# Gated grouped-query cross-attention and gated feed-forward over four batch groups

A Trainium2 kernel in raw Bass, and a series of changes to it. Each change is traced through the code, then its result is given.

The kernel walks four groups of four batch rows, three in a hardware loop and the last one unrolled. SP loads context, column tiles and row tiles into small raw buffers and stores the finished rows from x1 to out. Act copies raw tiles and matmul operands into a high part and dve subtracts it to get a low part, so that PE forms each fp32 product from three matmuls. PE writes scores, transposes, weighted values and projections into eight PSUM banks, while Pool zeroes the padded key and value buffers and normalises the probabilities. Hand-overs are ordered by counting semaphores whose thresholds inside a group are mostly a per-group total times g plus an offset.

## The inputs

The reference program's inputs, by name, type and shape:

~~~text
x: float32 [16, 128, 1024]
ctx_4096: float32 [16, 128, 1024]
g_xattn: float32 [1]
g_ffn: float32 [1]
L0_xattn_Wq: float32 [1024, 1024]
L0_xattn_Wk: float32 [1024, 256]
L0_xattn_Wv: float32 [1024, 256]
L0_xattn_Wo: float32 [1024, 1024]
L0_ffn_W_gate: float32 [2752, 1024]
L0_ffn_W_up: float32 [2752, 1024]
L0_ffn_W_down: float32 [1024, 2752]
~~~

## The kernel

This version passes the check below. Parts that the changes do not touch are left out, as marked.

~~~python
from contextlib import ExitStack
import concourse.bass as bass
from concourse import mybir
P = 128
BATCH, SEQ, D = 16, 128, 1024
HEADS, KV_HEADS, HD = 32, 8, 32
GQ = HEADS // KV_HEADS
F = 2752
EPS = 1e-5
SCALE = float(HD) ** -0.5
TOK = 512
NB = TOK // SEQ
NG = BATCH // NB
K8 = D // P
HALF = 512
NH = D // HALF
NQ = D // P
NKV = 2 * KV_HEADS * HD // P
FT = F // P
FR = F - FT * P
NC = NQ + NKV + 2 * FT + 1
WKV, WFF, WMIX = NQ, NQ + NKV, NC - 1
CS = 4
NO = D // P
NR = NO + FT + 1
RS = 4
UNITS = NB * NH * GQ
PAIRS = UNITS // 2
BLOCKS = 4
CHUNKS = (FT + 1) // 2
YN = NB * NH
LOOPS = 4
STEPS = UNITS + 3
F32 = mybir.dt.float32
F32R = mybir.dt.float32r
ACT = mybir.ActivationFunctionType
ALU = mybir.AluOpType
AX_X = mybir.AxisListType.X
def gated_cross_attention_ffn(nc, x, ctx_t, wc, wr, g_xattn, g_ffn, out):
    with ExitStack() as ctx:
        end = [(nc.sbuf_base + 31) // 32 * 32]
        def at(name, shape, dt, offset):
            return nc.alloc_sbuf_tensor_at(name, shape, dt, offset=offset)
        def sb(name, shape, dt=F32):
            size = 4
            for n in shape[1:]:
                size *= n
            offset = end[0]
            end[0] += (size + 31) // 32 * 32
            return at(name, shape, dt, offset), offset
# ... lines 51 to 93 left out
        ps = ctx.enter_context(nc.psum_tensor("ps", [P, 8, HALF], F32))
        def sem(name):
            return ctx.enter_context(nc.semaphore(name))
# ... lines 97 to 125 left out
        y_done = sem("y_done")
        passed = sem("passed")
        tg_ready = sem("tg_ready")
        kb_zero = sem("kb_zero")
# ... lines 130 to 145 left out
        def wcn(g, i, last):
            return g * NC + (NKV + i - (NKV if last and i >= WFF else 0))
        def used(g, i):
            return g * (NC - NKV) + (i + 1 - (NKV if i >= WFF else 0))
        def wc_arrived(g, i, last):
            per = (NC + 1) // 2 if i % 2 == 0 else NC // 2
            before = 2 + i // 2 - (NKV // 2 if last and i >= WFF else 0)
            return g * (16 * per) + 16 * (before + 1)
        def ct_arrived(G, b):
            return G * 32 + 16 * (b // 2 + 1)
        block = ctx.enter_context(nc.Block())
        @block.sync
        def _(sp):
            def load_wc(g, i, last, src=None):
                if not (isinstance(g, int) and g == -1):
                    sp.wait_ge(wc_lo, wcn(g, i, last) - (0 if i == 0 else 1))
                sp.dma_start(wc_raw[:, i % 2, :], wc[i] if src is None else src).then_inc(wc_in[i % 2], 16)
            def load_wr(g, i, src=None):
                if i > 0:
                    sp.wait_ge(wr_lo, g * NR + i)
                sp.dma_start(wr_raw[:, :], wr[i] if src is None else src).then_inc(wr_in, 16)
            def load_ct(G, b, src):
                if b >= 2:
                    sp.wait_ge(ct_lo, G * NB + (b - 1))
                sp.dma_start(ct_raw[:, b % 2, :], src).then_inc(ct_in[b % 2], 16)
            def body(g, last):
                for i in (4, 5):
                    load_wc(g, i, last)
                pos = [6, 7, 8, 9, 10, 11] if not last else [6, 7, 12, 13, 14, 15]
                for n, i in enumerate(pos):
                    load_wc(g, i, last)
                    if n < 4:
                        load_wr(g, n)
                load_wr(g, 4)
                if not last:
                    for i in (12, 13):
                        load_wc(g, i, last)
                sp.wait_ge(pv_done, g * PAIRS + PAIRS)
                if not last:
                    for b in range(2):
                        load_ct(g + 1, b, ctx_t[bass.ds(g * NB + (NB + b), 1), :, :].rearrange("o p n -> (o p) n"))
                src = x[g * NB:(g + 1) * NB] if last else x[bass.ds(g * NB, NB), :, :]
                sp.dma_start(x1[:, :, :], src.rearrange("t p n -> p t n")).then_inc(x1_in, 16)
                for i in (5, 6, 7):
                    load_wr(g, i)
                if not last:
                    for b in range(2, NB):
                        load_ct(g + 1, b, ctx_t[bass.ds(g * NB + (NB + b), 1), :, :].rearrange("o p n -> (o p) n"))
                load_wr(g, 8)
                if not last:
                    for i in (14, 15):
                        load_wc(g, i, last)
                    sp.wait_ge(kv_done, g * NB + 2 * NB)
                    src = x[bass.ds(g * NB + NB, NB), :, :]
                    sp.dma_start(xn[:, :, :], src.rearrange("t p n -> p t n")).then_inc(xn_in, 16)
                with sp.Fori(0, LOOPS) as i:
                    for c in range(4):
                        for n in (16 + 2 * c, 17 + 2 * c):
                            sp.wait_ge(wc_lo, wcn(g, n, last) - 1 + i * 8)
                            sp.dma_start(wc_raw[:, n % 2, :],
                                         wc[bass.ds(i * 8 + n, 1), :, :].rearrange("o p n -> (o p) n")
                                         ).then_inc(wc_in[n % 2], 16)
                        n = 9 + c
                        sp.wait_ge(wr_lo, g * NR + n + i * 4)
                        sp.dma_start(wr_raw[:, :],
                                     wr[bass.ds(i * 4 + n, 1), :, :].rearrange("o p n -> (o p) n")
                                     ).then_inc(wr_in, 16)
                for f in range(4 * LOOPS, FT + 1):
                    for n in (16 + 2 * f, 17 + 2 * f):
                        if n < NC:
                            load_wc(g, n, last)
                        elif n > NC and not last:
                            load_wc(g + 1, n - NC - 1, False)
                    if 9 + f < NR:
                        load_wr(g, 9 + f)
                for t in range(NB):
                    sp.wait_ge(y_free, g * (CHUNKS * YN) + (4 + (CHUNKS - 1) * YN + 2 * t + 2))
                    dst = out[g * NB + t] if last else out[bass.ds(g * NB + t, 1), :, :].rearrange("o p n -> (o p) n")
                    sp.dma_start(dst, x1[:, t, :]).then_inc(stored, 16)
            sp.sem_inc(stored, 1)
            sp.dma_start(gates[:, 0:1], bass.AP(g_xattn.tensor, 0, [[0, P], [1, 1]])).then_inc(gates_in, 16)
            sp.dma_start(gates[:, 1:2], bass.AP(g_ffn.tensor, 0, [[0, P], [1, 1]])).then_inc(gates_in, 16)
            load_ct(0, 0, ctx_t[0])
            load_wc(-1, WKV, False)
            load_wc(-1, WKV + 1, False)
            load_ct(0, 1, ctx_t[1])
            sp.wait_ge(wc_lo, 1)
            sp.dma_start(wc_raw[:, 0, :], wc[WKV + 2]).then_inc(wc_in[0], 16)
            sp.wait_ge(wc_lo, 2)
            sp.dma_start(wc_raw[:, 1, :], wc[WKV + 3]).then_inc(wc_in[1], 16)
            sp.dma_start(x1[:, :, :], x[0:NB].rearrange("t p n -> p t n")).then_inc(xn_in, 16)
            load_ct(0, 2, ctx_t[2])
            load_ct(0, 3, ctx_t[3])
            load_wc(0, 0, False)
            sp.wait_ge(wc_lo, 4)
            sp.dma_start(wc_raw[:, 1, :], wc[1]).then_inc(wc_in[1], 16)
            for i in (2, 3):
                load_wc(0, i, False)
            with sp.Fori(0, NG - 1) as g:
                body(g, False)
            body(NG - 1, True)
            sp.wait_ge(stored, 16 * NB * NG + 1)
        @block.gpsimd
        def _(pool):
            nc.gpsimd.memset(mhalf[:, :], -0.5)
            nc.gpsimd.memset(ident[:, :], 0.0).then_inc(ident_zero, 1)
            pool.wait_ge(ident_zero, 1)
            nc.gpsimd.affine_select(out=ident[:, :], in_=ident[:, :], compare_op=ALU.not_equal, fill=1.0,
                                    base=0, pattern=[[-1, P]], channel_multiplier=1).then_inc(consts, 1)
            pool.wait_ge(consts, 1)
            def rsqrt(G, t, mv_ready, per, done, n):
                pool.wait_ge(mv_ready, G * NB + (t + 1))
                pool.sem_inc(passed, 1)
                nc.gpsimd.tensor_scalar(ve[:, t:t + 1], mv[:, t, 1:2], EPS, None, ALU.add).then_inc(ve_ready, 1)
                pool.wait_ge(ve_ready, per)
                nc.gpsimd.tensor_tensor(rstd[:, t:t + 1], ve[:, t:t + 1], mhalf[:, :], ALU.pow).then_inc(done, 1)
            def body(g, last):
                pool.wait_ge(xt1_done, g * 8 + 8)
                pool.wait_ge(ct_lo, g * NB + NB)
                pool.sem_inc(passed, 1)
                for buf in (kb_h, kb_l, vp_h, vp_l):
                    ins = nc.gpsimd.memset(buf[:, :, :].bitcast(F32) if buf in (kb_h, kb_l)
                                           else buf[:, :, :, :].bitcast(F32), 0.0)
                ins.then_inc(kb_zero, 1)
                for n in range(UNITS):
                    pool.wait_ge(inverted, g * UNITS + (n + 1))
                    p = pb[:, n % 4, :].rearrange("p (j k) -> p j k", j=4)
                    r = bass.AP(rinv, (n % 4) * 4, [[16, P], [1, 4], [0, P]])
                    nc.gpsimd.tensor_tensor(p, p, r, ALU.mult).then_inc(normed, 1)
                for t in range(NB):
                    rsqrt(g, t, mv2, g * (2 * NB) + (NB + t + 1), rs2, None)
                if not last:
                    for t in range(NB):
                        rsqrt(g + 1, t, mv1, g * (2 * NB) + (2 * NB + t + 1), rs1, None)
            for t in range(NB):
                rsqrt(0, t, mv1, t + 1, rs1, None)
            with pool.Fori(0, NG - 1) as g:
                body(g, False)
            body(NG - 1, True)
        @block.scalar
        def _(act):
            def copy(out, in_, scale=1.0):
                return nc.scalar.activation(out, in_, ACT.Copy, scale=scale)
            def split_wc(g, i, last, extra=0, arrived=None):
                act.wait_ge(wc_in[i % 2], wc_arrived(g, i, last) + extra)
                copy(wc_h[:, i % CS, :, :], wc_raw[:, i % 2, :].rearrange("p (k m) -> p k m", k=K8)).then_inc(wc_hi, 1)
            def split_wr(g, i, extra=0):
                act.wait_ge(wr_in, g * (16 * NR) + 16 * (i + 1) + extra)
                copy(wr_h[:, i % RS, :], wr_raw[:, :]).then_inc(wr_hi, 1)
            def split_ct(G, b):
                act.wait_ge(ct_in[b % 2], ct_arrived(G, b))
                if b >= 2:
                    act.wait_ge(kv_done, G * NB + (b - 1))
                copy(ct_h[:, b % 2, :, :], ct_raw[:, b % 2, :].rearrange("p (k m) -> p k m", k=K8)).then_inc(ct_hi, 1)
            def kv_out(G, b):
                act.wait_ge(kv_done, G * NB + (b + 1))
                if b >= 2:
                    act.wait_ge(kt_done, G * NB + (b - 1))
                copy(kn[:, b % 2, :], ps[:, b % 2, 0:2 * P]).then_inc(k_nat, 1)
                copy(vc_h[:, b, :], ps[:, b % 2, 2 * P:4 * P]).then_inc(v_hi, 1)
            def kt_out(G, b):
                act.wait_ge(kt_done, G * NB + (b + 1))
                copy(kc_h[:, :, b * P:(b + 1) * P],
                     ps[:, 2 + b % 2, 0:2 * P].rearrange("p (a m) -> p a m", a=2)).then_inc(k_hi, 1)
            def xt_out(G, t, h, done, hi, bank):
                act.wait_ge(done, G * 8 + (2 * t + h + 1))
                copy(xt_h[:, 4 * h:4 * h + 4, t * P:(t + 1) * P],
                     ps[:, bank, :].rearrange("p (k m) -> p k m", k=4)).then_inc(hi, 1)
            def q_out(g, i):
                act.wait_ge(wc_used, used(g, i))
                copy(qo_h[:, i, :], ps[:, 6 + i % 2, :], SCALE).then_inc(q_hi, 1)
            def pt_out(g, n):
                m, gi = n // 2, n % 2
                act.wait_ge(pt_done, g * UNITS + (n + 1))
                if m >= 2:
                    act.wait_ge(pv_done, g * PAIRS + (m - 1))
                copy(pt_h[:, m % 2, :, gi * P:(gi + 1) * P],
                     ps[:, 3 + n % 2, :].rearrange("p (j q) -> p j q", j=4)).then_inc(pt_hi, 1)
            def exps(g, n):
                act.wait_ge(maxed, g * UNITS + (n + 1))
                if n >= 4:
                    act.wait_ge(pt_done, g * UNITS + (n - 3))
                for j in range(4):
                    ins = nc.scalar.activation(pb[:, n % 4, j * P:(j + 1) * P], ps[:, n % 3, j * P:(j + 1) * P],
                                               ACT.Exp, bias=nmx[:, n % 4, j:j + 1],
                                               accum_out=psum_[:, n % 4, j:j + 1])
                ins.then_inc(exped, 1)
            def o_out(g, m):
                k, b = m // NB, m % NB
                act.wait_ge(pv_done, g * PAIRS + (m + 1))
                copy(qo_h[:, 2 * k:2 * k + 2, b * P:(b + 1) * P],
                     ps[:, 5, 0:2 * P].rearrange("p (g q) -> p g q", g=2)).then_inc(o_hi, 1)
            def hidden(g, f, fi, iw, last, splits, tail=False):
                s = f % 2
                rows = P if not tail else FR
                act.wait_ge(wc_used, used(g, iw[0]) + fi * 8)
                if tail:
                    act.wait_ge(up_free, g * (FT + 1) + (FT + 2))
                else:
                    act.wait_ge(up_free, g * (FT + 1) + (f + 1) + fi * 4)
                if tail:
                    nc.scalar.activation(sg[0:FR, s, :], ps[0:FR, 2, :], ACT.Silu)
                    copy(sg[0:FR, 0, :], ps[FR:P, 2, :]).then_inc(gate_free, 1)
                else:
                    nc.scalar.activation(sg[:, s, :], ps[:, 2 * s, :], ACT.Silu).then_inc(gate_free, 1)
                splits()
                act.wait_ge(up_free, g * (FT + 1) + (f + 3) + fi * 4)
                copy(h_h[0:rows, f % 4, :], hf[0:rows, s, :]).then_inc(h_hi, 1)
            def body(g, last):
                def split_next(i):
                    j = i + 4 if (not last or i < 4) else i + 8
                    split_wc(g, j, last)
                for i in (0, 1):
                    q_out(g, i)
                    split_next(i)
                act.wait_ge(stored, g * (16 * NB) + 1)
                for n in range(STEPS + 1):
                    if n >= 5 and n % 2 == 1:
                        o_out(g, (n - 5) // 2)
                    if 2 <= n < UNITS + 2:
                        pt_out(g, n - 2)
                    if n < UNITS:
                        exps(g, n)
                    k = n // 8
                    if n % 8 == 4 and k < 3:
                        q_out(g, 2 * k + 2)
                        split_next(2 * k + 2)
                    if n % 8 == 7 and k < 3:
                        q_out(g, 2 * k + 3)
                        split_next(2 * k + 3)
                    if n in (2, 6, 10, 14):
                        split_wr(g, n // 4)
                for e in range(4):
                    act.wait_ge(o_first, g * 4 + (e + 1))
                    split_wr(g, 4 + e)
                    if e < 2 and not last:
                        split_ct(g + 1, e)
                G = g + 1
                if not last:
                    kv_out(G, 0)
                    split_ct(G, 2)
# ... lines 387 to 389 left out
                for t in range(NB):
                    for h in range(2):
                        if t == NB - 1 and h == 0 and not last:
                            for i in range(WFF, WFF + 4):
                                act.wait_ge(kv_done, g * NB + 2 * NB)
                                split_wc(g, i, last)
                            kt_out(G, 3)
                        xt_out(g, t, h, xt2_done, xt2_hi, 4 + 2 * (t % 2) + h)
                    if t < 2 and not last:
                        kv_out(G, t + 2)
                        kt_out(G, t + 1)
                with act.Fori(0, LOOPS) as i:
                    for c in range(4):
                        def splits(c=c):
                            split_wc(g, 16 + 2 * c, last, i * 64)
                            act.wait_ge(wc_used, used(g, 13 + 2 * c) + i * 8)
                            split_wc(g, 17 + 2 * c, last, i * 64)
                            split_wr(g, 8 + c, i * 64)
                        hidden(g, c, i, (WFF + 2 * c,), last, splits)
                for f in range(4 * LOOPS, FT + 1):
                    def splits(f=f):
                        for u in range(2):
                            n = 16 + 2 * f + u
                            if u and f < FT:
                                act.wait_ge(wc_used, used(g, 13 + 2 * f))
                            if n < NC:
                                split_wc(g, n, last)
                            elif n > NC and not last:
                                split_wc(g + 1, n - NC - 1, False)
                        split_wr(g, 8 + f)
                    hidden(g, f, 0, (WFF + 2 * f,), last, splits, tail=f == FT)
                if not last:
                    for t in range(NB):
                        for h in range(2):
                            xt_out(G, t, h, xt1_done, xt1_hi, (3, 0, 1, 2)[(2 * t + h) % 4])
            act.wait_ge(gates_in, 32)
            nc.scalar.activation(tg[:, :], gates[:, :], ACT.Tanh).then_inc(tg_ready, 1)
            act.wait_ge(tg_ready, 1)
            copy(tg[:, :], tg[:, :]).then_inc(gate_free, 2)
            split_ct(0, 0)
            for i in range(2):
                act.wait_ge(wc_in[i], 16)
                copy(wc_h[:, i, :, :], wc_raw[:, i, :].rearrange("p (k m) -> p k m", k=K8)).then_inc(wc_hi, 1)
            split_ct(0, 1)
            for i in range(2):
# ... lines 435 to 441 left out
            for t in range(NB):
                for h in range(2):
                    if t == NB - 1 and h == 0:
                        for i in range(4):
                            act.wait_ge(kv_done, NB)
                            split_wc(0, i, False)
                        kt_out(0, 3)
                    xt_out(0, t, h, xt1_done, xt1_hi, 4 + 2 * (t % 2) + h)
                if t < 2:
                    kv_out(0, t + 2)
                    kt_out(0, t + 1)
            with act.Fori(0, NG - 1) as g:
                body(g, False)
            body(NG - 1, True)
        @block.vector
        def _(dve):
            def minus(out, whole, hi):
                return nc.vector.tensor_tensor(out, whole, hi.bitcast(F32), ALU.subtract)
            def split_wc(g, i, last, extra=0):
                dve.wait_ge(wc_hi, wcn(g, i, last) + 1 + extra)
                minus(wc_l[:, i % CS, :, :], wc_raw[:, i % 2, :].rearrange("p (k m) -> p k m", k=K8),
                      wc_h[:, i % CS, :, :]).then_inc(wc_lo, 1)
            def split_wr(g, i, extra=0):
                dve.wait_ge(wr_hi, g * NR + (i + 1) + extra)
                minus(wr_l[:, i % RS, :], wr_raw[:, :], wr_h[:, i % RS, :]).then_inc(wr_lo, 1)
            def split_ct(G, b):
                dve.wait_ge(ct_hi, G * NB + (b + 1))
                minus(ct_l[:, b % 2, :, :], ct_raw[:, b % 2, :].rearrange("p (k m) -> p k m", k=K8),
                      ct_h[:, b % 2, :, :]).then_inc(ct_lo, 1)
            def v_out(G, b):
                dve.wait_ge(v_hi, G * NB + (b + 1))
                minus(vc_l[:, b, :], ps[:, b % 2, 2 * P:4 * P], vc_h[:, b, :]).then_inc(v_lo, 1)
            def k_out(G, b):
                dve.wait_ge(k_hi, G * NB + (b + 1))
                minus(kc_l[:, :, b * P:(b + 1) * P], ps[:, 2 + b % 2, 0:2 * P].rearrange("p (a m) -> p a m", a=2),
                      kc_h[:, :, b * P:(b + 1) * P]).then_inc(k_lo, 1)
            def xt_out(G, t, h, hi, lo, bank):
                dve.wait_ge(hi, G * 8 + (2 * t + h + 1))
                where = (slice(None), slice(4 * h, 4 * h + 4), slice(t * P, (t + 1) * P))
                minus(xt_l[where], ps[:, bank, :].rearrange("p (k m) -> p k m", k=4), xt_h[where]).then_inc(lo, 1)
            def q_out(g, i):
                dve.wait_ge(q_hi, g * NQ + (i + 1))
                nc.vector.scalar_tensor_tensor(qo_l[:, i, :], ps[:, 6 + i % 2, :], SCALE, qo_h[:, i, :].bitcast(F32),
                                               ALU.mult, ALU.subtract).then_inc(q_lo, 1)
            def build_kb(g, a, b):
                for kb, kc in ((kb_h, kc_h), (kb_l, kc_l)):
                    for j in range(4):
                        rows = slice(j * HD, (j + 1) * HD)
                        ins = nc.vector.tensor_copy(kb[rows, b, j * P:(j + 1) * P],
                                                    kc[rows, a, b * P:(b + 1) * P].bitcast(F32))
                ins.then_inc(kb_built, 1)
            def build_vp(g, m):
                a, b = m // NB // 2, m % NB
                for vp, vc in ((vp_h, vc_h), (vp_l, vc_l)):
                    dst = bass.AP(vp, (m % 2) * 4 * P, [[8 * P, P], [P + HD, 4], [1, HD]])
                    ins = nc.vector.tensor_copy(dst, vc[:, b, a * P:(a + 1) * P].rearrange("p (j d) -> p j d", j=4).bitcast(F32))
                ins.then_inc(vp_built, 1)
            def row_max(g, n):
                dve.wait_ge(s_done, g * UNITS + (n + 1))
                nc.vector.tensor_reduce(nmx[:, n % 4, :], ps[:, n % 3, :].rearrange("p (j k) -> p j k", j=4),
                                        AX_X, ALU.max, negate=True).then_inc(maxed, 1)
            def invert(g, n):
                dve.wait_ge(exped, g * UNITS + (n + 1))
                nc.vector.reciprocal(rinv[:, n % 4, :], psum_[:, n % 4, :]).then_inc(inverted, 1)
            def pt_out(g, n):
                m, gi = n // 2, n % 2
                dve.wait_ge(pt_hi, g * UNITS + (n + 1))
                where = (slice(None), m % 2, slice(None), slice(gi * P, (gi + 1) * P))
                minus(pt_l[where], ps[:, 3 + n % 2, :].rearrange("p (j q) -> p j q", j=4), pt_h[where]).then_inc(pt_lo, 1)
            def o_out(g, m):
                k, b = m // NB, m % NB
                dve.wait_ge(o_hi, g * PAIRS + (m + 1))
                where = (slice(None), slice(2 * k, 2 * k + 2), slice(b * P, (b + 1) * P))
                minus(qo_l[where], ps[:, 5, 0:2 * P].rearrange("p (g q) -> p g q", g=2), qo_h[where]).then_inc(o_lo, 1)
            def stats(G, t, src, counted, done):
                for h in range(2):
                    ins = nc.vector.bn_stats(st[:, t % 2, 6 * h:6 * h + 6], src[:, t, h * HALF:(h + 1) * HALF])
                ins.then_inc(counted, 1)
                dve.wait_ge(counted, G * NB + (t + 1))
                dve.sem_inc(passed, 1)
                nc.vector.bn_aggr(mv[:, t, :], st[:, t % 2, :]).then_inc(done, 1)
            def normalise(G, t, dst, src, rs, done):
                dve.wait_ge(rs, G * NB + (t + 1))
                nc.vector.tensor_scalar(dst, src, mv[:, t, 0:1], rstd[:, t:t + 1],
                                        ALU.subtract, ALU.mult).then_inc(done, 1)
            def hidden(g, f, fi, last, splits, tail=False):
                s = f % 2
                rows = P if not tail else FR
                dve.wait_ge(gate_free, g * (FT + 1) + (f + 3) + fi * 4)
                if tail:
                    nc.vector.tensor_tensor(hf[0:FR, s, :], sg[0:FR, s, :], sg[0:FR, 0, :], ALU.mult).then_inc(up_free, 1)
                else:
                    dve.wait_ge(wc_used, used(g, WFF + 1 + 2 * f) + fi * 8)
                    nc.vector.tensor_tensor(hf[:, s, :], sg[:, s, :], ps[:, 2 * s + 1, :], ALU.mult).then_inc(up_free, 1)
                splits()
                dve.wait_ge(h_hi, g * (FT + 1) + (f + 1) + fi * 4)
                minus(h_l[0:rows, f % 4, :], hf[0:rows, s, :], h_h[0:rows, f % 4, :]).then_inc(h_lo, 1)
            def add_y(g, c, fi):
                for idx in range(YN):
                    t, d = idx // NH, idx % NH
                    dve.wait_ge(y_done, g * (CHUNKS * YN) + (c * YN + idx + 1) + fi * (2 * YN))
                    place = x1[:, t, d * HALF:(d + 1) * HALF]
                    nc.vector.scalar_tensor_tensor(place, ps[:, 4 + idx % 4, :], tg[:, 1:2], place,
                                                   ALU.mult, ALU.add).then_inc(y_free, 1)
            def body(g, last):
                def split_next(i):
                    j = i + 4 if (not last or i < 4) else i + 8
                    split_wc(g, j, last)
# ... lines 550 to 559 left out
                for n in range(STEPS + 1):
# ... lines 561 to 569 left out
                    if n >= 11 and n % 2 == 1 and n <= 17:
                        b = (n - 11) // 2
                        dve.wait_ge(s_done, g * UNITS + (8 + 2 * b + 2))
                        build_kb(g, 1, b)
                    if n < UNITS:
# ... lines 575 to 588 left out
                G = g + 1
                dve.wait_ge(x1_in, g * 16 + 16)
                for t in range(NB):
# ... lines 592 to 598 left out
                    if t < 2:
                        normalise(g, t, xn2[:, t % 2, :], x1[:, t, :], rs2, xn2_ready)
                if not last:
                    v_out(G, 0)
                    split_ct(G, 2)
# ... lines 604 to 606 left out
                for t in range(NB):
                    for h in range(2):
                        if t == NB - 1 and h == 0 and not last:
                            for i in range(WFF, WFF + 4):
                                split_wc(g, i, last)
                            k_out(G, 3)
                        xt_out(g, t, h, xt2_hi, xt2_lo, 4 + 2 * (t % 2) + h)
                    if t < 2:
                        normalise(g, t + 2, xn2[:, t % 2, :], x1[:, t + 2, :], rs2, xn2_ready)
                        if not last:
                            v_out(G, t + 2)
                            k_out(G, t + 1)
                with dve.Fori(0, LOOPS) as i:
                    for c in range(4):
                        def splits(c=c):
                            split_wc(g, 16 + 2 * c, last, i * 8)
                            split_wc(g, 17 + 2 * c, last, i * 8)
                            split_wr(g, 8 + c, i * 4)
                        hidden(g, c, i, last, splits)
                    add_y(g, 0, i)
                    add_y(g, 1, i)
                for f in range(4 * LOOPS, FT + 1):
                    t = f - 4 * LOOPS
                    if t < NB and not last:
                        if t == 0:
                            dve.wait_ge(xn_in, g * 16 + 32)
                        stats(G, t, xn, st1, mv1)
                    def splits(f=f):
                        for u in range(2):
                            n = 16 + 2 * f + u
                            if n < NC:
                                split_wc(g, n, last)
                            elif n > NC and not last:
                                split_wc(g + 1, n - NC - 1, False)
                        split_wr(g, 8 + f)
                    hidden(g, f, 0, last, splits, tail=f == FT)
                    if t < NB and not last:
                        normalise(G, t, xn[:, t, :], xn[:, t, :], rs1, xn1_ready)
                    if t == 3:
                        add_y(g, 8, 0)
                        add_y(g, 9, 0)
                if not last:
                    for t in range(NB):
                        for h in range(2):
                            xt_out(G, t, h, xt1_hi, xt1_lo, (3, 0, 1, 2)[(2 * t + h) % 4])
                add_y(g, 10, 0)
            nc.vector.memset(st[:, 0, :], 0.0).then_inc(up_free, 2)
            nc.vector.memset(st[:, 1, :], 0.0).then_inc(y_free, 4)
            dve.wait_ge(up_free, 2)
            dve.wait_ge(y_free, 4)
# ... lines 657 to 676 left out
            for t in range(NB):
                for h in range(2):
                    if t == NB - 1 and h == 0:
                        for i in range(4):
                            split_wc(0, i, False)
# ... lines 682 to 690 left out
        def _(pe):
            def three(out, w_h, w_l, m_h, m_l, first, last):
                pe.matmul(out, w_h, m_h, start=first, stop=False)
                pe.matmul(out, w_h, m_l, start=False, stop=False)
                return pe.matmul(out, w_l, m_h, start=False, stop=last)
            def column_tile(out, i, ks):
                s = i % CS
                for k in ks:
                    ins = three(out, wc_h[:, s, k, :], wc_l[:, s, k, :], xt_h[:, k, :], xt_l[:, k, :],
                                k == 0, k == K8 - 1)
                return ins
            def q_tile(g, i, ks):
                if ks[0] == 0:
                    pe.wait_ge(wc_lo, wcn(g, i, False) + 1)
                    if i >= 2:
                        pe.wait_ge(q_lo, g * NQ + (i - 1))
                ins = column_tile(ps[:, 6 + i % 2, :], i, ks)
                if ks[-1] == K8 - 1:
                    ins.then_inc(wc_used, 1)
            def scores(g, n):
                k, b, gi = n // 8, n % 8 // 2, n % 2
                a, iq = k // 2, 2 * k + gi
                pe.wait_ge(q_lo, g * NQ + (iq + 1))
                pe.wait_ge(kb_built, g * (2 * NB) + (a * NB + b + 1))
                if n >= 3:
                    pe.wait_ge(exped, g * UNITS + (n - 2))
                toks = slice(b * P, (b + 1) * P)
                three(ps[:, n % 3, :], qo_h[:, iq, toks], qo_l[:, iq, toks], kb_h[:, b, :], kb_l[:, b, :],
                      True, True).then_inc(s_done, 1)
            def transpose_p(g, n):
                pe.wait_ge(normed, g * UNITS + (n + 1))
                if n >= 2:
                    pe.wait_ge(pt_lo, g * UNITS + (n - 1))
                for j in range(4):
                    ins = pe.transpose(ps[:, 3 + n % 2, j * P:(j + 1) * P], pb[:, n % 4, j * P:(j + 1) * P], ident[:, :])
                ins.then_inc(pt_done, 1)
            def weigh_values(g, m):
                pe.wait_ge(pt_lo, g * UNITS + (2 * m + 2))
                pe.wait_ge(vp_built, g * PAIRS + (m + 1))
                if m >= 1:
                    pe.wait_ge(o_lo, g * PAIRS + m)
                for j in range(4):
                    ins = three(ps[:, 5, 0:2 * P], vp_h[:, m % 2, j, :], vp_l[:, m % 2, j, :],
                                pt_h[:, m % 2, j, :], pt_l[:, m % 2, j, :], j == 0, j == 3)
                ins.then_inc(pv_done, 1)
            def o_part(e, t, d):
                toks, cols = slice(t * P, (t + 1) * P), slice(d * HALF, (d + 1) * HALF)
                return three(ps[:, 2 * t + d, :], qo_h[:, e, toks], qo_l[:, e, toks],
                             wr_h[:, e % RS, cols], wr_l[:, e % RS, cols], e == 0, e == NO - 1)
            def kv(G, b):
                pe.wait_ge(ct_lo, G * NB + (b + 1))
                if b >= 2:
                    pe.wait_ge(v_lo, G * NB + (b - 1))
                for k in range(K8):
                    ins = three(ps[:, b % 2, :].rearrange("p (s m) -> p s m", s=CS),
                                ct_h[:, b % 2, k, :], ct_l[:, b % 2, k, :], wc_h[:, :, k, :], wc_l[:, :, k, :],
                                k == 0, k == K8 - 1)
                ins.then_inc(kv_done, 1)
            def kt(G, b):
                pe.wait_ge(k_nat, G * NB + (b + 1))
                if b >= 2:
                    pe.wait_ge(k_lo, G * NB + (b - 1))
                for a in range(2):
                    ins = pe.transpose(ps[:, 2 + b % 2, a * P:(a + 1) * P], kn[:, b % 2, a * P:(a + 1) * P], ident[:, :])
                ins.then_inc(kt_done, 1)
            def xt(src, h, bank, done):
                for c in range(4):
                    k = 4 * h + c
                    ins = pe.transpose(ps[:, bank, c * P:(c + 1) * P], src[:, k * P:(k + 1) * P], ident[:, :])
                ins.then_inc(done, 1)
            def gate_up(g, f, fi, last):
                s = f % 2
                for u in range(2):
                    i = WFF + 2 * f + u
                    pe.wait_ge(wc_lo, wcn(g, i, last) + 1 + fi * 8)
                    pe.wait_ge(up_free if u else gate_free, g * (FT + 1) + (f + 1) + fi * 4)
                    column_tile(ps[:, 2 * s + u, :], i, range(K8)).then_inc(wc_used, 1)
            def down(g, c, fi):
                rows = [P, FR if c == CHUNKS - 1 else P]
                pe.wait_ge(wr_lo, g * NR + (NO + 2 * c + 2) + fi * 4)
                pe.wait_ge(h_lo, g * (FT + 1) + (2 * c + 2) + fi * 4)
                for idx in range(YN):
                    t, d = idx // NH, idx % NH
# ... lines 774 to 780 left out
            def body(g, last):
                pe.wait_ge(xt1_lo, g * 8 + 8)
                pe.wait_ge(y_free, g * (CHUNKS * YN) + 4)
                for i in (0, 1):
                    q_tile(g, i, range(K8))
                for n in range(STEPS):
                    k, r = n // 8, n % 8
                    if k < 3 and r < 7:
                        lo, hi = r * 16 // 7, (r + 1) * 16 // 7
                        for i in range(2):
                            ks = [w - 8 * i for w in range(lo, hi) if w // 8 == i]
                            if ks:
                                q_tile(g, 2 * k + 2 + i, ks)
                    if n < UNITS:
                        scores(g, n)
                    if 2 <= n < UNITS + 2:
                        transpose_p(g, n - 2)
                    if n >= 4 and n % 2 == 0:
                        weigh_values(g, (n - 4) // 2)
                pe.wait_ge(o_lo, g * PAIRS + PAIRS)
                pe.wait_ge(wr_lo, g * NR + 4)
                for e in range(4):
                    for t in range(NB):
                        for d in range(NH):
                            ins = o_part(e, t, d)
                    ins.then_inc(o_first, 1)
                for t in range(NB):
                    for e in range(4, NO):
                        if t == 0:
                            pe.wait_ge(wr_lo, g * NR + (e + 1))
                        for d in range(NH):
                            ins = o_part(e, t, d)
                    ins.then_inc(o_done, 1)
                G = g + 1
                def xt2(t):
                    pe.wait_ge(xn2_ready, g * NB + (t + 1))
                    for h in range(2):
                        if t < 2:
                            pe.wait_ge(x1_add, g * YN + (6 + 2 * t))
                        else:
                            pe.wait_ge(xt2_lo, g * 8 + (2 * (t - 2) + h + 1))
                        xt(xn2[:, t % 2, :], h, 4 + 2 * (t % 2) + h, xt2_done)
                if not last:
                    pe.wait_ge(wc_lo, wcn(g, WKV + 3, False) + 1)
                    pe.wait_ge(x1_add, g * YN + 2)
                    kv(G, 0)
# ... lines 827 to 855 left out
                pe.wait_ge(wc_lo, wcn(g, WMIX, last) + 1)
                pe.wait_ge(gate_free, g * (FT + 1) + (FT + 1))
                column_tile(ps[:, 2, :], WMIX, range(K8)).then_inc(wc_used, 1)
                if not last:
                    for t in range(NB):
                        pe.wait_ge(xn1_ready, g * NB + (NB + t + 1))
                        for h in range(2):
                            q = 2 * t + h
                            if q == 0:
                                pe.wait_ge(up_free, g * (FT + 1) + (FT + 1))
                            elif q == 1:
                                pe.wait_ge(gate_free, g * (FT + 1) + (FT + 2))
                            elif q == 2:
                                pe.wait_ge(up_free, g * (FT + 1) + (FT + 2))
                            elif q == 3:
                                pe.wait_ge(gate_free, g * (FT + 1) + (FT + 3))
                            else:
                                pe.wait_ge(xt1_lo, g * 8 + (8 + q - 3))
                            xt(xn[:, t, :], h, (3, 0, 1, 2)[q % 4], xt1_done)
                down(g, CHUNKS - 1, 0)
            def xt1_first(t):
                pe.wait_ge(xn1_ready, t + 1)
                for h in range(2):
                    if t >= 2:
                        pe.wait_ge(xt1_lo, 2 * (t - 2) + h + 1)
                    xt(x1[:, t, :], h, 4 + 2 * (t % 2) + h, xt1_done)
# ... lines 882 to 898 left out
def kernel(x, ctx_4096, g_xattn, g_ffn, L0_xattn_Wq, L0_xattn_Wk, L0_xattn_Wv, L0_xattn_Wo,
# ... lines 900 to 903 left out
    def columns(w):
        n = w.shape[1] // P
        return w.reshape(K8, P, n, P).transpose(2, 1, 0, 3).reshape(n, P, K8 * P)
    def heads(w):
        return w.reshape(D, 2, 4, GQ, HD).transpose(0, 1, 3, 2, 4).reshape(D, D)
# ... lines 909 to 922 left out
    for name, a in given.items():
        a = np.ascontiguousarray(a)
        arrays[f"in_{name}"] = a
        args.append(nc.dram_tensor(f"in_{name}", a.shape, mybir.dt.from_np(a.dtype), kind="ExternalInput").ap())
    out = nc.dram_tensor("out", (BATCH, SEQ, D), F32, kind="ExternalOutput").ap()
# ... lines 928 to 931 left out
~~~

## The check

Each version is built for the chip and then run in the instruction-level simulator with its race detector on. The run must end, and the outputs must be finite and agree with the reference within bounds. A version can fail by a data race (a PSUM bank conflict among them), a semaphore race, a deadlock, NaN or inf, wrong values, a read of memory that it has not written, or a refusal by the build. The simulator fills memory that was never written with NaN and refuses most reads of bytes that still belong to an earlier tile.

## Change 1, to the kernel above

~~~diff
--- before.py
+++ after.py
@@ -30,7 +30,7 @@
 CHUNKS = (FT + 1) // 2
 YN = NB * NH
 LOOPS = 4
-STEPS = UNITS + 3
+STEPS = UNITS + 4
 F32 = mybir.dt.float32
 F32R = mybir.dt.float32r
 ACT = mybir.ActivationFunctionType
@@ -161,7 +161,7 @@
                     sp.wait_ge(wc_lo, wcn(g, i, last) - (0 if i == 0 else 1))
                 sp.dma_start(wc_raw[:, i % 2, :], wc[i] if src is None else src).then_inc(wc_in[i % 2], 16)
             def load_wr(g, i, src=None):
-                if i > 0:
+                if not (isinstance(g, int) and g == 0 and i == 0):
                     sp.wait_ge(wr_lo, g * NR + i)
                 sp.dma_start(wr_raw[:, :], wr[i] if src is None else src).then_inc(wr_in, 16)
             def load_ct(G, b, src):
@@ -173,9 +173,9 @@
                     load_wc(g, i, last)
                 pos = [6, 7, 8, 9, 10, 11] if not last else [6, 7, 12, 13, 14, 15]
                 for n, i in enumerate(pos):
-                    load_wc(g, i, last)
                     if n < 4:
                         load_wr(g, n)
+                    load_wc(g, i, last)
                 load_wr(g, 4)
                 if not last:
                     for i in (12, 13):
@@ -216,13 +216,14 @@
                             load_wc(g, n, last)
                         elif n > NC and not last:
                             load_wc(g + 1, n - NC - 1, False)
+                    if f == FT and not last:
+                        load_wc(g + 1, 3, False)
                     if 9 + f < NR:
                         load_wr(g, 9 + f)
                 for t in range(NB):
                     sp.wait_ge(y_free, g * (CHUNKS * YN) + (4 + (CHUNKS - 1) * YN + 2 * t + 2))
                     dst = out[g * NB + t] if last else out[bass.ds(g * NB + t, 1), :, :].rearrange("o p n -> (o p) n")
                     sp.dma_start(dst, x1[:, t, :]).then_inc(stored, 16)
-            sp.sem_inc(stored, 1)
             sp.dma_start(gates[:, 0:1], bass.AP(g_xattn.tensor, 0, [[0, P], [1, 1]])).then_inc(gates_in, 16)
             sp.dma_start(gates[:, 1:2], bass.AP(g_ffn.tensor, 0, [[0, P], [1, 1]])).then_inc(gates_in, 16)
             load_ct(0, 0, ctx_t[0])
@@ -244,7 +245,7 @@
             with sp.Fori(0, NG - 1) as g:
                 body(g, False)
             body(NG - 1, True)
-            sp.wait_ge(stored, 16 * NB * NG + 1)
+            sp.wait_ge(stored, 16 * NB * NG)
         @block.gpsimd
         def _(pool):
             nc.gpsimd.memset(mhalf[:, :], -0.5)
@@ -358,7 +359,7 @@
                 for i in (0, 1):
                     q_out(g, i)
                     split_next(i)
-                act.wait_ge(stored, g * (16 * NB) + 1)
+                act.wait_ge(stored, g * (16 * NB))
                 for n in range(STEPS + 1):
                     if n >= 5 and n % 2 == 1:
                         o_out(g, (n - 5) // 2)
@@ -416,6 +417,8 @@
                                 split_wc(g, n, last)
                             elif n > NC and not last:
                                 split_wc(g + 1, n - NC - 1, False)
+                        if f == FT and not last:
+                            split_wc(g + 1, 3, False)
                         split_wr(g, 8 + f)
                     hidden(g, f, 0, (WFF + 2 * f,), last, splits, tail=f == FT)
                 if not last:
@@ -638,6 +641,8 @@
                                 split_wc(g, n, last)
                             elif n > NC and not last:
                                 split_wc(g + 1, n - NC - 1, False)
+                        if f == FT and not last:
+                            split_wc(g + 1, 3, False)
                         split_wr(g, 8 + f)
                     hidden(g, f, 0, last, splits, tail=f == FT)
                     if t < NB and not last:
@@ -793,12 +798,16 @@
                                 q_tile(g, 2 * k + 2 + i, ks)
                     if n < UNITS:
                         scores(g, n)
+                    else:
+                        if n == UNITS:
+                            pe.wait_ge(wr_lo, g * NR + 4)
+                        w = range((n - UNITS) * 2, min(8, (n - UNITS) * 2 + 3)) if False else []
                     if 2 <= n < UNITS + 2:
                         transpose_p(g, n - 2)
                     if n >= 4 and n % 2 == 0:
                         weigh_values(g, (n - 4) // 2)
+                weigh_values(g, PAIRS - 1)
                 pe.wait_ge(o_lo, g * PAIRS + PAIRS)
-                pe.wait_ge(wr_lo, g * NR + 4)
                 for e in range(4):
                     for t in range(NB):
                         for d in range(NH):
~~~

The change lengthens STEPS, drops the initial increment of stored and its offsets, reorders and guards weight loads, moves a wr_lo wait earlier, adds column-tile-3 load and splits for the next group, and adds a closing weigh_values call. Two things are to be checked: whether pv_done rises by exactly PAIRS per group, and whether wc_in, wc_hi and wc_lo advance as wc_arrived and wcn count.

With STEPS at 36, `if n >= 4 and n % 2 == 0:` calls weigh_values at n = 4, 6, ..., 34. That is m = 0 to 15, sixteen calls, and n = 35 is odd. The added `weigh_values(g, PAIRS - 1)` is a seventeenth. In group 0 it waits for pt_lo 32, vp_built 16 and o_lo 15, all passed by the sixteenth call, so PE goes straight on and rewrites `ps[:, 5, 0:2 * P]`.

The sixteenth increment of pv_done also releases act's o_out(0, 15), which copies that same region on all 128 partitions. The seventeenth call does not ask for o_lo 16, so nothing orders PE's write against act's read. The Trainium skill's page "PSUM — Partial Sum Buffer" counts this pair in one bank and quadrant as a collision.

The weight counts hold a second fault. At f = 21, n = 59 already loads and splits tile 3 of the next group, so the added lines do it twice. That comes at the end of group 0, after bank 5 has been hit.

Verdict: it fails with a data race.

Result: the version failed with a data race.

~~~text
PsumBankConflict: PSUM bank conflict (core 0): Activation READ(ps) and the earlier PE WRITE(ps) both use PSUM bank 5, partitions 0-31, and nothing orders them: the earlier instruction is PE instruction #747 and engine Activation is only synchronized with PE instructions through #744. Two engines may not access one 2048-byte PSUM bank within the same 32-partition quadrant at the same time, reads included and whether or not their bytes overlap (here partitions 0-127 on PE and 0-127 on Activation): the bank is one single-ported RAM per partition and the hardware does not arbitrate. On trn2 the NEFF runs to completion and NRT reports TRAINIUM_NC_ERROR_TYPE_PSUM_COLLISION (NRT_EXEC_COMPLETED_WITH_ERR, code 1004), a colliding read can return corrupted data and a colliding Activation or DVE write is mostly dropped; measured for every pairing of a PE write, an Activation read or write and a DVE read or write in one block, clean across quadrants and across banks. Order the two with a semaphore wait, or put them on different banks. (neuron-cc's scheduler fences such pairs, in a pass concourse does not run; Tile serializes the accesses to each PSUM bank.)
[cut]
~~~

## Change 2, to the kernel above

~~~diff
--- before.py
+++ after.py
@@ -161,7 +161,7 @@
                     sp.wait_ge(wc_lo, wcn(g, i, last) - (0 if i == 0 else 1))
                 sp.dma_start(wc_raw[:, i % 2, :], wc[i] if src is None else src).then_inc(wc_in[i % 2], 16)
             def load_wr(g, i, src=None):
-                if i > 0:
+                if not (isinstance(g, int) and g == 0 and i == 0):
                     sp.wait_ge(wr_lo, g * NR + i)
                 sp.dma_start(wr_raw[:, :], wr[i] if src is None else src).then_inc(wr_in, 16)
             def load_ct(G, b, src):
@@ -222,7 +222,6 @@
                     sp.wait_ge(y_free, g * (CHUNKS * YN) + (4 + (CHUNKS - 1) * YN + 2 * t + 2))
                     dst = out[g * NB + t] if last else out[bass.ds(g * NB + t, 1), :, :].rearrange("o p n -> (o p) n")
                     sp.dma_start(dst, x1[:, t, :]).then_inc(stored, 16)
-            sp.sem_inc(stored, 1)
             sp.dma_start(gates[:, 0:1], bass.AP(g_xattn.tensor, 0, [[0, P], [1, 1]])).then_inc(gates_in, 16)
             sp.dma_start(gates[:, 1:2], bass.AP(g_ffn.tensor, 0, [[0, P], [1, 1]])).then_inc(gates_in, 16)
             load_ct(0, 0, ctx_t[0])
@@ -244,7 +243,7 @@
             with sp.Fori(0, NG - 1) as g:
                 body(g, False)
             body(NG - 1, True)
-            sp.wait_ge(stored, 16 * NB * NG + 1)
+            sp.wait_ge(stored, 16 * NB * NG)
         @block.gpsimd
         def _(pool):
             nc.gpsimd.memset(mhalf[:, :], -0.5)
@@ -358,7 +357,7 @@
                 for i in (0, 1):
                     q_out(g, i)
                     split_next(i)
-                act.wait_ge(stored, g * (16 * NB) + 1)
+                act.wait_ge(stored, g * (16 * NB))
                 for n in range(STEPS + 1):
                     if n >= 5 and n % 2 == 1:
                         o_out(g, (n - 5) // 2)
~~~

The change removes SP's initial increment of stored, lowers both waits on stored by one, and makes load_wr wait on wr_lo for its first tile too. Two things are to be checked: whether act's wait on stored, with a threshold starting at zero, is accepted and still covers the previous group's stores, and whether wr_lo reaches g * NR before load_wr(g, 0) without needing a later load.

Each of SP's four stores per group adds 16 to stored, so the stores before group g add up to 64g, the threshold of `act.wait_ge(stored, g * (16 * NB))`. In group 0 the semaphore holds 0, which meets 0, and no earlier store exists. Group g's own stores wait for y_free counts that need act's h_hi of that group, so they cannot fill the count. At 64g every counted store has landed in full, and the final 256 is 16 stores times 16.

wr_lo rises by NR = 30 per group, and its last increment is dve's `split_wr(g, 8 + f)` at f = 21. Its row tile is loaded at f = 20, and column tiles 2 and 3, split just before it, at f = 21. dve, a strict FIFO, issues it ahead of `add_y(g, 10, 0)`. SP's fourth store waits for y_free at 88(g + 1) + 4, which takes all eight increments of that add_y. SP therefore enters the next body with wr_lo already at 30(g + 1).

Verdict: it passes the check.

Result: the version passed the check.

## Change 3, to the kernel above

~~~diff
--- before.py
+++ after.py
@@ -244,7 +244,7 @@
             with sp.Fori(0, NG - 1) as g:
                 body(g, False)
             body(NG - 1, True)
-            sp.wait_ge(stored, 16 * NB * NG + 1)
+            sp.wait_ge(stored, 16 * NB * NG)
         @block.gpsimd
         def _(pool):
             nc.gpsimd.memset(mhalf[:, :], -0.5)
~~~

The change lowers SP's final wait on stored from 16 * NB * NG + 1 to 16 * NB * NG and leaves the initial increment of one in place. Two things are to be checked: whether the final wait passes only once every store to out has fully landed, and whether act's wait on stored, still offset by one, matches the count that the increment and the stores produce.

SP runs `sp.sem_inc(stored, 1)` once and then issues `sp.dma_start(dst, x1[:, t, :]).then_inc(stored, 16)` four times in each of four groups. The full count is 1 + 16 * 16 = 257. Each store covers 128 partitions, so it runs on 16 engines with eight rows each, and the Trainium skill's page "DMA: Bandwidth & Descriptors" states that each engine adds 1 when its own share has landed and that only the full 16 means all of it has.

The final wait now asks for 256, which is met by 1 + 255. The last group's four stores can be in flight together, so the missing increment can belong to any of them. SP then leaves its last wait while eight rows of out are still on their way, and no later SP line waits for them.

Act's `act.wait_ge(stored, g * (16 * NB) + 1)` asks for 64g + 1, the initial 1 plus all 4g earlier stores at 16 each. That count is exact, so the second place holds.

Verdict: it fails with a semaphore race.

Result: the version failed with a semaphore race.

~~~text
SemaphoreRace: SP (I-9214) waits for semaphore $110 stored >= 256, which can be met part-way through SP (I-711) (incremented it to 209), SP (I-713) (incremented it to 225), SP (I-715) (incremented it to 241), SP (I-717) (incremented it to 257): on hardware the wait may pass before all of it has landed.
~~~
